# A change to a kernel

A Trainium2 kernel in raw Bass. Each change is traced through the code before it is run; then its result is given, and at the end why.

## The inputs

The reference program's inputs, by name, type and shape:

~~~text
L0_attn_a_x: float32 [8, 512, 256]
L0_attn_a_Wq: float32 [512, 256]
L0_attn_a_Wkv_down: float32 [64, 256]
L0_attn_a_Wk_up: float32 [512, 64]
L0_attn_a_Wv_up: float32 [512, 64]
L0_attn_a_Wo: float32 [256, 512]
L0_attn_b_w_qkv: float32 [256, 768]
L0_attn_b_b_qkv: float32 [768]
L0_attn_b_w_out: float32 [256, 256]
L0_attn_b_b_out: float32 [256]
L0_ffn_wqkv: float32 [2, 256, 1536]
L0_ffn_q_scale: float32 [2, 64]
L0_ffn_k_scale: float32 [2, 64]
L0_ffn_wo: float32 [2, 512, 256]
L0_ffn_ln_g: float32 [2, 256]
L0_ffn_ln_b: float32 [2, 256]
L0_ffn_w1: float32 [2, 256, 1364]
L0_ffn_b1: float32 [2, 1364]
L0_ffn_w2: float32 [2, 682, 256]
L0_ffn_b2: float32 [2, 256]
~~~

## The kernel

This version passes the check below. Parts that the changes do not touch are left out, as marked.

~~~python
from contextlib import ExitStack
import numpy as np
import concourse.bass as bass
from concourse import mybir
F32 = mybir.dt.float32
ALU = mybir.AluOpType
ACT = mybir.ActivationFunctionType
AX = mybir.AxisListType.X
P = 128
SEQS, TOKENS, DIM = 8, 512, 256
TILES = TOKENS // P
FC = DIM // P
HEADS, HD = 8, 64
INNER = HEADS * HD
PAIRS = HEADS // 2
RANK = 64
BHEADS, BHD, BROW = 16, 16, 32
GROUPS = BHEADS * BROW // P
HID = int(DIM * 4 * 2 / 3)
HC = -(-HID // P)
HLAST = HID - (HC - 1) * P
GATE_AT = 64
WLAST = GATE_AT + HLAST
UP = 2 * (HC - 1) * P + 2 * WLAST
DEPTH = 2
WINDOW = 128
EPS_LN, EPS_B = 1e-5, 1e-6
DEN_MIN, DEN_MAX = 1e-12, 2.0 ** 62
MASKED = -1e30
LOW = 3e38
EXP_TABLES = "natural_log_exp_and_others"
PLAN = [("a", 0), ("f", 0), ("f", 1), ("b", 0), ("f", 0), ("f", 1)]
UNITS = len(PLAN) * SEQS
A_PAIRS = 1
B_TILES = [(1, 0), (2,), (3,)]
BSTEPS = BHEADS // 2 * len(B_TILES)
def b_blocks(i):
    out, at = [], 0
    for t in B_TILES[i % 3]:
        out.append((t, at, P * (t + 1)))
        at += P * (t + 1)
    return out
def b_width(i):
    return sum(n for _, _, n in b_blocks(i))
B_TURNS = [([(0, 0), (1, 0)], [(0, 1), (0, 2), (1, 1), (1, 2)]),
           ([(0, 0), (0, 1), (1, 0), (1, 1)], [(0, 2), (1, 2)]),
           ([(0, 0), (0, 1), (1, 0), (1, 1)], [(0, 3), (1, 3), (0, 2), (1, 2)])]
B_OWN = [4, 2, 2]
UP_G = [(0, 1), (2, 3), (4,)]
DOWN_TILES = [0, 2, 1, 3]
UP_H = [(HC - 1, 0), (1, 2), (3, 4)]
LAST_ROWS = [slice(0, HLAST), slice(GATE_AT, WLAST)]
def up_at(kind, m):
    if m == HC - 1:
        return 2 * (HC - 1) * P, WLAST
    return m * P + ((HC - 1) * P if kind == "up_g" else 0), P
def turned_to(i, k, block):
    for half in range(2):
        if (k, block) in B_TURNS[i % 3][half]:
            return 512 * half + P * B_TURNS[i % 3][half].index((k, block))
def tile_part(k, t):
    return k // 2 * 4 + 2 * t + k % 2
def stage_of(u):
    return PLAN[u // SEQS][0]
def depth_of(u):
    return PLAN[u // SEQS][1]
STEPS = {"a": 2 * HEADS, "f": HEADS, "b": BSTEPS}
PER_OUT = {"a": 4, "f": 2, "b": 6}
ATT = [(u, k) for u in range(UNITS) for k in range(STEPS[stage_of(u)])]
FIRST_B = [stage for stage, _ in PLAN].index("b") * SEQS
def early(u, k):
    return u == FIRST_B and k < 3
def early_group(u, k):
    return u == FIRST_B and k < 6
RINGS = {"a": (6, 4), "f": (4, 2), "b": (4, 2)}
def ring_slots():
    slots, before, last = {}, {}, {}
    for n, (u, k) in enumerate(ATT):
        n_prob, n_pt = RINGS[stage_of(u)]
        if early(u, k):
            n_prob = 2
        names = {"prob": f"prob{n % n_prob}", "st": f"st{n % 4}", "pt": f"pt{n % n_pt}"}
        slots[u, k] = names
        before[u, k] = {kind: last.get(name) for kind, name in names.items()}
        for name in names.values():
            last[name] = (u, k)
    return slots, before
SLOTS, BEFORE = ring_slots()
ENGINE = {}
# ... lines 90 to 97 left out
B_COST = {"bclip": (0.08, 0.262), "bnum": (0.1, 0.21), "bguess": (0.15, 0.475), "bclose": (0.1, 0.277), "bmul": (0.45, 0.525),
          "exp": (0.64, 0.24), "mix": (0.05, 0.305)}
def cost(kind, u, i):
# ... lines 101 to 114 left out
        "pt_a": {"a": 0.59, "f": 0.57}, "pt_b": {"a": 0.65, "f": 0.5}}
    if kind in by_stage:
        return by_stage[kind][st]
    if kind in ("up_g", "gate") and i == 2:
        return {"up_g": 1.78, "gate": 0.7}[kind]
    if kind == "down":
        return 2.9 if i % 2 else 2.3
    flat = {"xt": 0.95, "qk": 3.7, "vv": 3.7, "spread": 0.93, "aq": 3.6, "lat": 2.9, "fold_q": 2.5, "fold_o": 2.5, "fold_q_c": 1.03, "fold_o_c": 1.23, "bqkv": 3.3,
            "bk": 0.65, "bq": 0.62, "proj": 1.72, "xt2": 1.0, "up_g": 3.55, "up_h": 3.55, "down": 2.85, "sel": 2.5, "fan": 0.62,
            "xt_c": 1.12, "raw": 1.9, "v_c": 1.0, "q_c": 0.57, "aq_c": 0.95, "av_c": 0.4, "bsq": 0.82,
            "bk_c": 0.5, "bq_c": 0.5, "out": 0.53, "olog": 1.12, "out_b": 0.62, "osum": 1.2,
            "gelu": 5.6, "bn_h": 1.9, "nrm_h": 1.4, "cos": 1.25, "ss": 1.65, "join": 2.8, "k_c": 0.6, "ak_c": 0.65,
            "row": 0.85, "bss": 0.6, "res": 1.2,
# ... lines 128 to 131 left out
LANDING = {"load_in": 9.0, "load_sel": 3.0, "load_out": 6.0, "load_rot": 6.0, "load_up": 12.0, "kept": 5.0, "moved": 3.2, "dup_a": 2.6, "dup_b": 2.6, "back_in": 4.0}
def paired(u, k):
    return (u, k if stage_of(u) == "b" else k | 1)
def normed_before(u):
    return max([v for v in range(u) if stage_of(v) != "f" or depth_of(v) == 0], default=-1)
def parts_of(u):
    st, n, b = stage_of(u), u // SEQS, u % SEQS
    steps, out = STEPS[st], []
    final = (lambda k, i=0: (k, u, i))
    def put(kind, i, due, *follows):
        out.append((kind, i, due, [f for f in follows if f is not None]))
    def made():
        if n == 0:
            return None
        if PLAN[n - 1][0] != "f":
            return ("res", u - SEQS, 0)
        return ("back" if PLAN[n - 1][1] == DEPTH - 1 else "res2", u - SEQS, 0)
    def used(v):
        return ("mix", v, STEPS[stage_of(v)] - 1) if v >= 0 else None
    h = u - 1.0
    if b == 0:
        old = u - 1
        put("load_in", 0, h, *([] if n == 0 else [("qk", old, 3), ("vv", old, 1)] if PLAN[n - 1][0] == "f" else
# ... lines 155 to 226 left out
        at = u + k / steps
        turned = [("turn_a", *old["prob"]), ("turn_b", *old["prob"])] if old["prob"] else []
# ... lines 229 to 289 left out
        per = PER_OUT[st]
# ... lines 291 to 310 left out
    after = lambda late: u + .9 if u == FIRST_B - 1 else u + 1 + late
# ... lines 312 to 323 left out
    put("gelu", 0, after(.5), final("gate", HC // 2 - 1), final("up_h", 0))
    for i in range(HC // 2):
        put("up_h", i, after(.6 + .1 * i), final("xt2_c"), final("gate", HC // 2 - 1))
        put("hid", i, after(.6 + .1 * i), final("up_h", i), final("gelu"))
    for i in range(TILES):
        put("down", i, after(.9), final("hid", HC // 2 - 1), ("load_up", n * SEQS, 0))
    put("res2", 0, after(.95), final("down", 3), final("bias"))
    if depth_of(u) == DEPTH - 1:
        put("back_in", 0, after(.3), final("xt2"), ("back", u - 1, 0), ("kept", u - SEQS, 0))
        put("back", 0, after(.95), final("res2"), final("back_in"))
        if u >= UNITS - SEQS:
            put("store", 0, u + 2, final("back"))
    return out
READERS = {"xt": ["xt_c"], "qk": ["raw"], "vv": ["v_c"], "spread": ["q_c", "k_c"], "aq": ["aq_c"], "lat": ["ak_c", "av_c"],
           "fold_q": ["fold_q_c"], "fold_o": ["fold_o_c"], "bqkv": ["row"], "bk": ["bk_c"], "bq": ["bq_c"], "bden": ["bclip"],
           "bdot": ["bnum"], "score": ["low", "exp"], "turn_a": ["pt_a"], "turn_b": ["pt_b"], "sel": ["olog", "osum"], "fan": ["out_b"], "xt2": ["xt2_c"],
           "up_g": ["gate"], "up_h": ["hid"], "proj": ["res"], "down": ["res2"]}
def holder_of(part):
    kind, u, i = part
    if kind == "turn_b" and stage_of(u) == "b":
        return ("turn_a", u, i)
    return (kind, u, 0) if kind in ("proj", "down") else part
NARROW = ("bk", "bq", "turn_a", "turn_b", "sel", "fan")
BANKS = 7
def rooms(part):
    kind, u, i = part
    st = stage_of(u)
    pairs, single = [(f"wide{k}", (2 * k, 2 * k + 1)) for k in range(3)], (f"bank{BANKS - 1}", (BANKS - 1,))
    if st == "a" and kind in ("score", "turn_a", "turn_b"):
        return [single] + [(f"bank{k}", (k,)) for k in range(A_PAIRS * 2, BANKS - 1)]
    if kind in NARROW and not (kind == "turn_a" and st == "b"):
        return [single]
    return pairs[:A_PAIRS] if st == "a" else pairs
def readers_of(part):
    kind, u, i = part
    last = [(r, u, 0 if kind in ("proj", "down") else i) for r in READERS[kind]]
    if kind == "turn_a" and stage_of(u) == "b":
        last.append(("pt_b", u, i))
    if kind == "score" and stage_of(u) == "f":
        last.remove(("exp", u, i))
    return last
HOP = 0.2
PATIENCE = 0.3
# ... lines 367 to 375 left out
    end, place, before = {}, {}, {}
# ... lines 377 to 451 left out
ORDER, PLACE, HELD, QUEUES = ordered()
NTH = {part: k + 1 for kind in QUEUES for k, part in enumerate(QUEUES[kind])}
def nth(kind, u, i=0):
    return NTH.get((kind, u, i), 0)
def local_span(t):
    return slice(256 * t + (P if t == 0 else 0), 256 * (t + 1))
class Gate:
    def __init__(self, eng):
        self.eng, self.seen = eng, {}
    def wait_ge(self, sem, value):
        if value > self.seen.get(id(sem), 0):
            self.seen[id(sem)] = value
            self.eng.wait_ge(sem, value)
class Signals:
    pass
SEMS = ("const zero bn_h var_h rstd_h nrm_h xt xt_c qk raw sq sin cos ss clip rn add join spread q_c k_c vv v_c "
        "load_fold fold_q fold_q_c fold_o fold_o_c aq aq_c lat ak_c av_c bqkv row bsq bv bss brow bk bk_c bq bq_c bias_b "
        "score bden bdot low inv exp wt wt_b bclip bnum bln bguess bclose binv bmul turn_a turn_b neg pt_a pt_b mix sel fan out olog oexp osum out_b load_sel "
        "proj res moved bn_f bn_f2 var_f rstd_f nrm_f bias xt2 xt2_c up_g gate gelu up_h hid down res2 back_in back store "
        "load_in load_out load_small load_up load_down load_rot dup_a dup_b rot pad_v pad_out pad_down").split()
def build(nc, d):
    stack = ExitStack()
    with stack:
        def sb(name, *shape):
            return stack.enter_context(nc.sbuf_tensor(name, [P, *shape], F32))
        S = {name: stack.enter_context(nc.semaphore("s_" + name)) for name in SEMS}
        S_X = [stack.enter_context(nc.semaphore(f"s_x{b}")) for b in range(SEQS)]
        S_SAVED = [stack.enter_context(nc.semaphore(f"s_saved{b}")) for b in range(SEQS)]
        resid = sb("resid", SEQS, TILES, DIM)
        w_in = sb("w_in", 3072)
# ... lines 482 to 484 left out
        w_down = sb("w_down", HC, DIM)
# ... lines 486 to 490 left out
        ident = sb("ident", P)
        local_mask = sb("local_mask", 2 * P)
        causal_floor = sb("causal_floor", 5 * P)
        causal_keep = sb("causal_keep", P)
# ... lines 495 to 504 left out
        hid = sb("hid", HC, TOKENS)
        raw = [sb(f"raw{s}", 2 * INNER) for s in range(2)]
        sines = [sb(f"sines{s}", 2 * INNER) for s in range(2)]
        turned = [sb(f"turned{s}", 2 * INNER) for s in range(2)]
# ... lines 509 to 512 left out
        stat_f = sb("stat_f", 112)
        st = {f"st{i}": sb(f"st{i}", 16) for i in range(4)}
        over4 = lambda a: a.rearrange("p (g n) -> p g n", g=GROUPS)
        prob = {f"prob{i}": sb(f"prob{i}", 2 * TOKENS) for i in range(4)}
        prob_t = {f"pt{i}": sb(f"pt{i}", 2 * TOKENS) for i in range(2)}
        by_head = lambda a, n: a.rearrange("p (h n) -> p h n", n=n)
        fold_wq, fold_wo = ([by_head(a[0:HD, :], DIM) for a in two_of] for two_of in (raw, sines))
        fold_wk, fold_wv = (by_head(turned[1][0:HD, at:at + 512], RANK) for at in (0, 512))
        b_hid = hid[:, :, :].rearrange("p m n -> p (m n)")
        prob["prob4"], prob["prob5"] = b_hid[:, 0:1024], b_hid[:, 1024:2048]
        prob_t["pt2"], prob_t["pt3"] = b_hid[:, 2048:3072], x_2[:, 0:1024]
        b_den = [w_up_room[:, 0:768], w_up_room[:, 768:1536], w_up_room[:, 1536:2560]]
        b_inv = [x_2[:, 0:768], x_2[:, 768:1536], b_hid[:, 2048:3072]]
        q_half, k_half = w_up_room[:, 2560:3072], x_2[:, 1536:2048]
# ... lines 527 to 529 left out
        def rows_home(u, g):
            return early_rows if early_group(u, 6 * g) else [q_rows[g % 2], k_rows[g % 2], q_half, k_half]
        def close_home(u, i):
            pair = [prob["prob2"], prob["prob3"]] if early(u, i) else [a[(nth("bguess", u, i) - 1) % 3] for a in (b_den, b_inv)]
            return [a[:, 0:2 * b_width(i)] for a in pair]
        def close_free(gate, u, i):
            if early(u, i):
                gate.wait_ge(S["bmul"], nth("bmul", u, i) - 1)
                gate.wait_ge(S["turn_a"], nth("turn_a", u - 1, STEPS["f"] - 1))
                gate.wait_ge(S["turn_b"], nth("turn_b", u - 1, STEPS["f"] - 1))
            else:
                gate.wait_ge(S["bmul"], nth("bmul", u, i) - 3)
                if u == FIRST_B:
                    gate.wait_ge(S["down"], nth("down", u - 1, TILES - 1))
                    gate.wait_ge(S["up_h"], nth("up_h", u - 1, len(UP_H) - 1))
                    gate.wait_ge(S["back"], nth("back", u - 1))
# ... lines 546 to 550 left out
        wide = {f"wide{i}": stack.enter_context(nc.psum_tensor(f"wide{i}", [P, 1024], F32)) for i in range(3)}
        o_ps = stack.enter_context(nc.psum_tensor("o_ps", [P, 512], F32))
        turn_ps = stack.enter_context(nc.psum_tensor("turn_ps", [P, 512], F32))
# ... lines 554 to 557 left out
        def rows4(a, t, lo, n):
            return a[:, :, t * P:(t + 1) * P].rearrange("p g (h e) -> p g h e", e=BROW)[:, :, :, lo:lo + n]
        def load_count(n, of):
            per = {"load_in": {"a": 1, "f": 1, "b": 2}, "load_out": {"a": 0, "f": 1, "b": 5}}[of]
            return 16 * sum(per[PLAN[k][0]] for k in range(n + 1))
        def f_count(n):
            return sum(PLAN[k][0] == "f" for k in range(n + 1))
        def resid_ready(gate, u):
            n, b = u // SEQS, u % SEQS
            if n == 0:
                gate.wait_ge(S_X[b], 16)
            elif PLAN[n - 1][0] != "f":
                gate.wait_ge(S["res"], nth("res", u - SEQS))
            elif PLAN[n - 1][1] == DEPTH - 1:
                gate.wait_ge(S["back"], nth("back", u - SEQS))
            else:
                gate.wait_ge(S["res2"], nth("res2", u - SEQS))
        low_after, low_total = {}, 0
        for _, u, i in QUEUES["low"]:
            low_total += TILES if stage_of(u) == "f" else 1
            low_after[u, i] = low_total
        def low_count(u, i):
            return low_after[u, i]
        def psum_read(pe, part):
# ... lines 582 to 584 left out
            elif kind == "aq":
                pe.wait_ge(S["aq_c"], nth("aq_c", u, i))
            elif kind == "lat":
                pe.wait_ge(S["ak_c"], nth("ak_c", u))
                pe.wait_ge(S["av_c"], nth("av_c", u))
            elif kind == "fold_q":
                pe.wait_ge(S["fold_q_c"], 1)
            elif kind == "fold_o":
                pe.wait_ge(S["fold_o_c"], 1)
            elif kind == "bqkv":
                pe.wait_ge(S["row"], nth("row", u, i))
            elif kind == "qk":
                pe.wait_ge(S["sq"], nth("raw", u, i))
# ... lines 598 to 635 left out
        def prob_free(gate, u, i):
            if BEFORE[u, i]["prob"]:
                gate.wait_ge(S["turn_a"], nth("turn_a", *BEFORE[u, i]["prob"]))
                gate.wait_ge(S["turn_b"], nth("turn_b", *BEFORE[u, i]["prob"]))
        def st_free(gate, u, i):
            if BEFORE[u, i]["st"]:
                v, j = BEFORE[u, i]["st"]
                if stage_of(v) == "b":
                    gate.wait_ge(S["exp"], nth("exp", v, j))
                else:
                    gate.wait_ge(S["wt"], nth("wt", v, j))
                if stage_of(v) == "a":
                    gate.wait_ge(S["wt_b"], nth("inv", v, j))
        def pt_free(gate, u, i):
            if BEFORE[u, i]["pt"]:
                gate.wait_ge(S["mix"], nth("mix", *paired(*BEFORE[u, i]["pt"])))
        def att_done(gate, u):
            if u >= 0:
                gate.wait_ge(S["mix"], nth("mix", u, STEPS[stage_of(u)] - 1))
        def x_t_read(gate, u):
            if u < 0:
                return
            if stage_of(u) == "a":
                gate.wait_ge(S["aq"], nth("aq", u, 1))
                gate.wait_ge(S["lat"], nth("lat", u))
            elif stage_of(u) == "b":
                gate.wait_ge(S["bqkv"], nth("bqkv", u, TILES - 1))
            else:
                gate.wait_ge(S["qk"], nth("qk", u, TILES - 1))
                gate.wait_ge(S["vv"], nth("vv", u, 1))
        def rows_free(gate, u, g):
            if g >= 2:
                gate.wait_ge(S["bdot"], nth("bdot", u, 6 * (g - 1) - 1))
            elif u > 3 * SEQS:
                gate.wait_ge(S["bdot"], nth("bdot", u - 1, 6 * (g + 3) - 1))
            elif g == 0:
                gate.wait_ge(S["join"], nth("join", u - 1, TILES - 1))
            else:
                gate.wait_ge(S["down"], nth("down", u - 1, TILES - 1))
        def heads(a):
            return a.rearrange("p (h e) -> p h e", e=HD)
        def halves(a):
            return a.rearrange("p (h u e) -> p h u e", u=2, e=HD // 2)
        def b_rows(i):
            return [slice(k * b_width(i) + at, k * b_width(i) + at + n) for k in range(2) for t, at, n in b_blocks(i)]
        def blocks(a):
            return a.rearrange("p (c n) -> p c n", n=P)
        def two(a, n):
            return a.rearrange("p (k n) -> p k n", k=2)[:, :, n]
        block = stack.enter_context(nc.Block())
        @block.tensor
        def tensor_program(eng):
            pe = Gate(eng)
            def mm(out, lhsT, rhs, start, stop):
                return eng.matmul(out, lhsT, rhs, start=start, stop=stop, skip_group_check=True)
            def tr(out, in_):
                return eng.transpose(out, in_, ident[:, :])
            pe.wait_ge(S["const"], 16 * 4)
            for part in ORDER["PE"]:
                kind, u, i = part
                s, n, b = u % 2, u // SEQS, u % SEQS
                ps = buffers.get(PLACE.get(part))
                for held in HELD.get(part, ()):
                    psum_read(pe, held)
# ... lines 700 to 735 left out
                elif kind == "aq":
                    pe.wait_ge(S["xt_c"], nth("xt_c", u))
                    pe.wait_ge(S["fold_q_c"], 1)
                    for k in range(2):
                        for c in range(FC):
                            at = c * INNER + (2 * i + k) * P
                            last = mm(ps[:, k * 512:(k + 1) * 512], w_in[:, at:at + P], x_t[:, c, 1:1 + TOKENS],
                                      c == 0, c == FC - 1)
                    last.then_inc(S["aq"], 1)
                elif kind == "lat":
                    pe.wait_ge(S["xt_c"], nth("xt_c", u))
# ... lines 747 to 750 left out
                    for t in range(TILES):
                        for c in range(FC):
                            at = 1024 + c * 2 * RANK
                            last = mm(ps[:, 512 + t * RANK:512 + (t + 1) * RANK], x_t[:, c, 1 + t * P:1 + (t + 1) * P],
                                      w_in[:, at:at + RANK], c == 0, c == FC - 1)
                    last.then_inc(S["lat"], 1)
                elif kind == "fold_q":
                    pe.wait_ge(S["load_fold"], 16 * 6)
                    for h in range(HEADS):
                        for c in range(FC):
                            at = c * INNER + h * HD
                            last = mm(ps[:, at:at + RANK], fold_wq[h // 4][:, h % 4, c * P:(c + 1) * P], fold_wk[:, h, :],
                                      True, True)
                    last.then_inc(S["fold_q"], 1)
                elif kind == "fold_o":
                    pe.wait_ge(S["load_fold"], 16 * 6)
                    for h in range(HEADS):
                        r, at = 64 * (h % 2), h // 2 * DIM
                        last = mm(ps[r:r + 64, at:at + DIM], fold_wv[:, h, :], fold_wo[h // 4][:, h % 4, :], True, True)
                    last.then_inc(S["fold_o"], 1)
                elif kind == "bqkv":
                    pe.wait_ge(S["xt_c"], nth("xt_c", u))
                    pe.wait_ge(S["load_in"], load_count(n, "load_in"))
                    for c in range(FC):
                        for lo, w in ((0, 512), (512, 256)):
                            at = c * 3 * DIM + lo
                            last = mm(ps[:, lo:lo + w], x_t[:, c, 1 + i * P:1 + (i + 1) * P], w_in[:, at:at + w],
                                      c == 0, c == FC - 1)
                    last.then_inc(S["bqkv"], 1)
                elif kind in ("bk", "bq"):
                    pe.wait_ge(S["brow"], nth("brow", u, TILES - 1))
                    src = (k_t if kind == "bk" else q_t)[s]
                    for t in range(TILES):
# ... lines 784 to 932 left out
                    last.then_inc(S[kind], 1)
                elif kind == "down":
                    pe.wait_ge(S["hid"], nth("hid", u, HC // 2 - 1))
                    pe.wait_ge(S["load_down"], 48 * f_count(n))
                    t = DOWN_TILES[i]
                    for m in range(HC - 1):
                        last = mm(ps[:, t * DIM:(t + 1) * DIM], hid[:, m, t * P:(t + 1) * P], w_down[:, m, :], m == 0, False)
                    if i % 2:
                        for t in DOWN_TILES[i - 1:i + 1]:
                            last = mm(ps[:, t * DIM:(t + 1) * DIM], hid[LAST_ROWS[t // 2], HC - 1, t * P:(t + 1) * P],
                                      w_down[LAST_ROWS[t // 2], HC - 1, :], False, True)
                    last.then_inc(S["down"], 1)
        @block.scalar
        def scalar_program(eng):
            act = Gate(eng)
            table = [None]
            def exp_tables():
                if table[0] != "exp":
                    table[0] = "exp"
                    eng.preload_act_table_set(EXP_TABLES)
            for part in ORDER["ACT"]:
# ... lines 954 to 956 left out
                if kind == "xt_c":
# ... lines 958 to 961 left out
                    eng.activation(x_t[:, 0, 1:1 + TOKENS], ps[:, 0:TOKENS], ACT.Copy)
                    eng.activation(x_t[:, 1, 1:1 + TOKENS], ps[:, TOKENS:2 * TOKENS], ACT.Copy).then_inc(S["xt_c"], 1)
                elif kind == "raw":
                    ps = wide[PLACE["qk", u, i]]
# ... lines 966 to 971 left out
                    act.wait_ge(S["bss"], nth("bss", u - 1, TILES - 1))
                    eng.activation(turned[(o - 1) % 2][:, :], ps[:, :], ACT.Square).then_inc(S["sq"], 1)
                elif kind == "v_c":
                    act.wait_ge(S["vv"], o)
                    att_done(act, u - 2)
                    eng.activation(v[s][:, 2 * i:2 * i + 2, :].rearrange("p t n -> p (t n)"),
                                   wide[PLACE["vv", u, i]][:, :], ACT.Copy).then_inc(S["v_c"], 1)
                elif kind == "q_c":
                    act.wait_ge(S["spread"], o)
# ... lines 981 to 984 left out
                elif kind == "aq_c":
                    act.wait_ge(S["aq"], o)
                    att_done(act, u - 2)
                    eng.activation(q_t[s][:, 2 * i:2 * i + 2, :].rearrange("p c n -> p (c n)"),
                                   wide[PLACE["aq", u, i]][:, :], ACT.Copy, scale=HD ** -0.5).then_inc(S["aq_c"], 1)
                elif kind == "av_c":
                    act.wait_ge(S["lat"], o)
                    att_done(act, u - 2)
                    eng.activation(v[s][:, 0, 0:TILES * RANK], wide[PLACE["lat", u, 0]][:, 512:512 + TILES * RANK], ACT.Copy
                                   ).then_inc(S["av_c"], 1)
                elif kind == "fold_q_c":
                    act.wait_ge(S["fold_q"], 1)
                    eng.activation(w_in[:, 0:FC * INNER], wide[PLACE["fold_q", u, 0]][:, :], ACT.Copy
                                   ).then_inc(S["fold_q_c"], 1)
                elif kind == "bsq":
                    act.wait_ge(S["row"], o)
                    act.wait_ge(S["bss"], o - 1)
                    act.wait_ge(S["spread"], nth("spread", u - 1, TILES - 1))
                    row = raw[(o - 1) % 2]
                    eng.activation(turned[1][:, 0:2 * DIM], row[:, 0:2 * DIM], ACT.Square).then_inc(S["bsq"], 1)
                    act.wait_ge(S["pad_v"], min(u - 3 * SEQS, 1) + 1)
                    att_done(act, u - 2)
                    eng.activation(v[s][:, i, :].rearrange("p (h e) -> p h e", e=BROW)[:, :, 0:BHD],
                                   row[:, 2 * DIM:3 * DIM].rearrange("p (h e) -> p h e", e=BHD), ACT.Copy
                                   ).then_inc(S["bv"], 1)
                elif kind == "bk_c":
                    act.wait_ge(S["bk"], o)
                    rows_free(act, u, i)
                    eng.activation(rows_home(u, i)[1], turn_ps[:, :], ACT.Copy).then_inc(S["bk_c"], 1)
                elif kind == "bq_c":
                    act.wait_ge(S["bq"], o)
                    rows_free(act, u, i)
                    eng.activation(rows_home(u, i)[0], turn_ps[:, :], ACT.Copy).then_inc(S["bq_c"], 1)
                elif kind == "bnum":
                    w = b_width(i)
# ... lines 1020 to 1093 left out
        def vector_program(eng):
            dve = Gate(eng)
            def eps_added(stat):
                var = stat[:, 64:64 + 2 * TILES].rearrange("p (t c) -> p t c", c=2)[:, :, 1]
                return eng.tensor_scalar(stat[:, 80:80 + TILES], var, EPS_LN, None, ALU.add)
            def normalised(dst, src, stat, t):
                return eng.tensor_scalar(dst, src, stat[:, 64 + 2 * t:65 + 2 * t], stat[:, 96 + t:97 + t],
                                         ALU.subtract, ALU.mult)
            for part in ORDER["DVE"]:
# ... lines 1103 to 1164 left out
                    eng.tensor_copy(k_t[s][:, 0, :], wide[PLACE["lat", u, 0]][:, 0:TOKENS]).then_inc(S["ak_c"], 1)
                elif kind == "fold_o_c":
                    dve.wait_ge(S["fold_o"], 1)
                    eng.tensor_copy(w_out[:, :], wide[PLACE["fold_o", u, 0]][:, :]).then_inc(S["fold_o_c"], 1)
                elif kind == "row":
                    row = raw[(o - 1) % 2]
                    dve.wait_ge(S["bqkv"], o)
                    dve.wait_ge(S["load_in"], load_count(n, "load_in"))
                    dve.wait_ge(S["brow"], o - 2)
                    dve.wait_ge(S["bv"], o - 2)
                    dve.wait_ge(S["sin"], nth("sin", u - 1, TILES - 1))
                    dve.wait_ge(S["cos"], nth("cos", u - 1, TILES - 1))
                    eng.tensor_tensor(row[:, 0:3 * DIM], wide[PLACE["bqkv", u, i]][:, 0:3 * DIM], qkv_bias, ALU.add
                                      ).then_inc(S["row"], 1)
                elif kind == "bss":
                    dve.wait_ge(S["bsq"], o)
                    dve.wait_ge(S["brow"], o - 2)
                    dve.wait_ge(S["rn"], nth("rn", u - 1, TILES - 1))
                    eng.tensor_reduce(ss[(o - 1) % 2][:, 0:2, :].rearrange("p z h -> p (z h)"),
                                      turned[1][:, 0:2 * DIM].rearrange("p (h e) -> p h e", e=BHD),
                                      AX, ALU.add).then_inc(S["bss"], 1)
                elif kind == "bclip":
                    w = b_width(i)
                    den, ps = close_home(u, i)[0], wide[PLACE["bden", u, i]]
                    dve.wait_ge(S["const"], 16 * 4)
                    dve.wait_ge(S["bden"], o)
                    close_free(dve, u, i)
                    at = P * (2, 1, 0)[i % 3]
                    eng.scalar_tensor_tensor(out=two(den, slice(0, w)), in0=two(ps[:, :], slice(0, w)), scalar=DEN_MAX,
                                             in1=causal_floor[:, at:at + w].unsqueeze(1).to_broadcast([P, 2, w]),
                                             op0=ALU.min, op1=ALU.max).then_inc(S["bclip"], 1)
# ... lines 1196 to 1210 left out
                        last = eng.tensor_tensor_reduce(pr[:, side], pr[:, side], inv[:, side], -1.0, -LOW, ALU.mult,
                                                        ALU.max, sm[:, 8 + c:9 + c])
                    last.then_inc(S["bmul"], 1)
                elif kind == "low" and stage_of(u) == "f":
                    pr, sm = prob[SLOTS[u, i]["prob"]], st[SLOTS[u, i]["st"]]
                    ps = wide[PLACE["score", u, i]]
                    dve.wait_ge(S["const"], 16 * 4)
                    dve.wait_ge(S["score"], nth("score", u, i))
                    prob_free(dve, u, i)
                    st_free(dve, u, i)
                    for t in range(TILES):
                        eng.tensor_tensor_reduce(pr[:, local_span(t)], ps[:, local_span(t)],
                                                 local_mask[:, P if t == 0 else 0:256], -1.0, LOW, ALU.add, ALU.min,
                                                 sm[:, t:t + 1]).then_inc(S["low"], 1)
                elif kind == "low" and stage_of(u) == "a":
# ... lines 1226 to 1228 left out
                    eng.tensor_reduce(st[SLOTS[u, step]["st"]][:, t:t + 1], buffers[PLACE["score", u, i]][:, :], AX, ALU.max,
                                      negate=True).then_inc(S["low"], 1)
                elif kind == "inv":
                    sm = st[SLOTS[u, i]["st"]]
# ... lines 1233 to 1315 left out
                elif kind == "hid":
# ... lines 1317 to 1319 left out
                    for k, m in enumerate(UP_H[i]):
# ... lines 1321 to 1323 left out
                        for rows, cols in parts:
                            last = eng.scalar_tensor_tensor(
                                out=hid[rows, m, cols], in0=ps[rows, 512 * k + cols.start:512 * k + cols.stop],
                                scalar=bias_up[rows, m:m + 1], in1=hid[rows, m, cols], op0=ALU.add, op1=ALU.mult)
                    last.then_inc(S["hid"], 1)
                elif kind == "res2":
                    dst = resid[:, b].rearrange("p t f -> p (t f)")
                    dve.wait_ge(S["down"], nth("down", u, TILES - 1))
                    dve.wait_ge(S["bias"], nth("bias", u))
                    eng.tensor_tensor(dst, wide[PLACE["down", u, 0]][:, :], dst, ALU.add).then_inc(S["res2"], 1)
        @block.gpsimd
        def gpsimd_program(eng):
            pool = Gate(eng)
            eng.memset(minus_half[:, :], -0.5)
            eng.memset(x_t[:, :, 0:1], 0.0).then_inc(S["zero"], 1)
            eng.memset(shifted[:, :, :], 0.0).then_inc(S["zero"], 1)
            pool.wait_ge(S["zero"], 2)
            for part in ORDER["POOL"]:
                kind, u, i = part
                s, n, b = u % 2, u // SEQS, u % SEQS
                o = NTH[part]
                if kind == "rstd_h":
                    pool.wait_ge(S["var_h"], o)
                    eng.tensor_tensor(stat_h[:, 96:96 + TILES], stat_h[:, 80:80 + TILES], minus_half[:, 0:TILES], ALU.pow
                                      ).then_inc(S["rstd_h"], 1)
                elif kind == "bias_b":
                    pool.wait_ge(S["nrm_h"], nth("nrm_h", u))
                    pool.wait_ge(S["load_out"], load_count(n, "load_out"))
                    eng.tensor_tensor(resid[:, b], resid[:, b], bias_row[:, :].unsqueeze(1).to_broadcast([P, TILES, DIM]),
                                      ALU.add).then_inc(S["bias_b"], 1)
                elif kind == "pad_v":
                    att_done(pool, u - 2)
# ... lines 1356 to 1393 left out
                elif kind == "brow":
# ... lines 1395 to 1403 left out
                    eng.tensor_scalar(rows4(k_t[s], i, BHD + 1, 1), one4(small[:, 1, :]), 1.0, 1.0, ALU.mult, ALU.mult
                                      ).then_inc(S["brow"], 1)
                elif kind == "wt":
                    pr, sm = prob[SLOTS[u, i]["prob"]], st[SLOTS[u, i]["st"]]
                    pool.wait_ge(S["inv"], o)
                    if stage_of(u) == "f":
                        for t in range(TILES):
# ... lines 1411 to 1415 left out
                elif kind == "rstd_f":
                    pool.wait_ge(S["var_f"], o)
                    eng.tensor_tensor(stat_f[:, 96:96 + TILES], stat_f[:, 80:80 + TILES], minus_half[:, 0:TILES], ALU.pow
                                      ).then_inc(S["rstd_f"], 1)
                elif kind == "bias":
                    pool.wait_ge(S["nrm_f"], TILES * o)
                    pool.wait_ge(S["load_small"], 16 * 9 * f_count(n))
                    eng.tensor_tensor(resid[:, b], resid[:, b], bias_row[:, :].unsqueeze(1).to_broadcast([P, TILES, DIM]),
                                      ALU.add).then_inc(S["bias"], 1)
                elif kind == "back":
                    dst = resid[:, b].rearrange("p t f -> p (t f)")
                    pool.wait_ge(S["back_in"], 16 * o)
                    pool.wait_ge(S["res2"], nth("res2", u))
                    eng.tensor_tensor(dst, dst, x_n2[:, :, :].rearrange("p t f -> p (t f)"), ALU.add
                                      ).then_inc(S["back"], 1)
        @block.sync
        def sync_program(eng):
            sp = Gate(eng)
            def dma(dst, src):
                return eng.dma_start(dst, src, allow_slow_non_contiguous=True)
            def over(a, c):
                return a.rearrange("p (c n) -> p c n", c=c)
            def rows_of(a):
                return a.rearrange("(c p) n -> p c n", p=P)
            dma(resid[:, 0], d["x"][0].rearrange("(t p) f -> p t f", p=P)).then_inc(S_X[0], 16)
            dma(ident[:, :], d["ident"]).then_inc(S["const"], 16)
            dma(local_mask[:, :], d["local_mask"]).then_inc(S["const"], 16)
            dma(causal_floor[:, :], d["causal_floor"]).then_inc(S["const"], 16)
            dma(causal_keep[:, :], d["causal_keep"]).then_inc(S["const"], 16)
            for part in ORDER["SP"]:
                kind, u, i = part
                n, b = u // SEQS, u % SEQS
                what, depth = PLAN[n]
                if kind == "load_in":
                    if n:
                        x_t_read(sp, u - 1)
                        if PLAN[n - 1][0] == "b":
                            sp.wait_ge(S["row"], nth("row", u - 1, TILES - 1))
                    if what == "a":
                        by_rows = lambda a: a.rearrange("(h e) n -> e h n", e=HD)
                        for k in range(2):
                            dma(fold_wq[k], by_rows(d["a_wq"][k * 256:k * 256 + 256])).then_inc(S["load_fold"], 16)
                        dma(fold_wk, by_rows(d["a_wk"])).then_inc(S["load_fold"], 16)
                        dma(over(w_in[:, 1024:1280], FC), rows_of(d["a_wd_t"])).then_inc(S["load_in"], 16)
                        dma(fold_wv, by_rows(d["a_wv"])).then_inc(S["load_fold"], 16)
                        for k in range(2):
                            dma(fold_wo[k], by_rows(d["a_wo_t"][k * 256:k * 256 + 256])).then_inc(S["load_fold"], 16)
                        for k in range(1, SEQS):
                            dma(resid[:, k], d["x"][k].rearrange("(t p) f -> p t f", p=P)).then_inc(S_X[k], 16)
                    elif what == "b":
                        dma(over(w_in[:, 0:FC * 3 * DIM], FC), rows_of(d["b_wqkv"])).then_inc(S["load_in"], 16)
                        dma(qkv_bias, d["b_bqkv"].unsqueeze(0).to_broadcast([P, 3 * DIM])).then_inc(S["load_in"], 16)
                    else:
                        dma(over(w_in[:, :], FC), rows_of(d["f_wqkv"][depth])).then_inc(S["load_in"], 16)
                elif kind == "load_sel":
                    sp.wait_ge(S["down"], nth("down", u - 1, TILES - 1))
                    dma(sum_rows, d["sum_rows"]).then_inc(S["load_sel"], 16)
                    dma(sum_fan, d["sum_fan"]).then_inc(S["load_sel"], 16)
                elif kind == "load_out":
                    if n:
                        sp.wait_ge(S["proj"], nth("proj", u - 1, TILES - 1))
                    if what == "b":
                        sp.wait_ge(S["pad_out"], nth("pad_out", u))
                        for j in range(4):
                            dma(over(w_out[32 * j:32 * j + BHD, :], GROUPS),
                                d["b_wout"].rearrange("(g j e) n -> j e g n", g=GROUPS, e=BHD)[j]
                                ).then_inc(S["load_out"], 16)
                        sp.wait_ge(S["bias"], nth("bias", u - 1))
                        dma(bias_row[:, :], d["b_bout"].unsqueeze(0).to_broadcast([P, DIM])).then_inc(S["load_out"], 16)
                    else:
                        dma(over(w_out[:, :], PAIRS), rows_of(d["f_wo"][depth])).then_inc(S["load_out"], 16)
                elif kind == "load_rot":
                    if PLAN[n - 1][0] != "a":
# ... lines 1489 to 1529 left out
                elif kind == "back_in":
                    sp.wait_ge(S["xt2"], nth("xt2", u))
                    sp.wait_ge(S["back"], o_before(part))
                    sp.wait_ge(S_SAVED[b], 16 if n < 3 else 32)
                    dma(x_n2[:, :, :].rearrange("p t f -> p (t f)"), d["kept"][b]).then_inc(S["back_in"], 16)
                elif kind in ("dup_a", "dup_b"):
                    half = 0 if kind == "dup_a" else 1
                    here, there = slice(64 * half, 64 * half + 64), slice(64 - 64 * half, 128 - 64 * half)
                    sp.wait_ge(S["bk_c"], nth("bk_c", u, i))
                    sp.wait_ge(S["bq_c"], nth("bq_c", u, i))
                    if i:
                        sp.wait_ge(S["bdot"], nth("bdot", u, 6 * (i - 1) + 3 * half + 2))
                    elif u > 3 * SEQS:
                        sp.wait_ge(S["bdot"], nth("bdot", u - 1, 18 + 3 * half + 2))
                    else:
                        sp.wait_ge(S["join"], nth("join", u - 1, TILES - 1))
                    if u == FIRST_B and i:
                        sp.wait_ge(S["down"], nth("down", u - 1, TILES - 1))
                        sp.wait_ge(S["back"], nth("back", u - 1))
                    q_in, k_in, q_out, k_out = rows_home(u, i)
                    dma(q_out[there, :], q_in[here, :]).then_inc(S[kind], 16)
                    dma(k_out[there, :], k_in[here, :]).then_inc(S[kind], 16)
                elif kind == "store":
                    sp.wait_ge(S["back"], nth("back", u))
                    dma(d["out"][b].rearrange("(t p) f -> p t f", p=P), resid[:, b]).then_inc(S["store"], 16)
            sp.wait_ge(S["store"], 16 * SEQS)
def o_before(part):
    return NTH[part] - 1
def constants():
    half = np.arange(0, HD, 2, dtype=np.float32)
# ... lines 1560 to 1574 left out
    sums, fan = np.zeros((GROUPS, P, BHEADS)), np.zeros((GROUPS, BHEADS, P))
# ... lines 1576 to 1585 left out
def kernel(**inputs):
# ... lines 1587 to 1598 left out
    values, gate = arrays["f_w1"][:, :, :HID], arrays["f_w1"][:, :, HID:]
# ... lines 1600 to 1607 left out
    d = {k[3:]: nc.dram_tensor(k, v.shape, F32, kind="ExternalInput").ap() for k, v in arrays.items()}
    d["out"] = nc.dram_tensor("out", (SEQS, TOKENS, DIM), F32, kind="ExternalOutput").ap()
    d["kept"] = nc.dram_tensor("kept", (SEQS, P, TILES * DIM), F32).ap()
# ... lines 1611 to 1614 left out
~~~

## The check

Each version is built for the chip and then run in the instruction-level simulator with its race detector on. The run must end, and the outputs must be finite and agree with the reference within bounds. A version can fail by a data race, a semaphore race, a deadlock, NaN or inf, wrong values, a read of memory that it has not written, or a refusal by the build. The simulator fills memory that was never written with NaN and refuses most reads of bytes that still belong to an earlier tile.

## Change 1, to the kernel above

~~~diff
--- before.py
+++ after.py
@@ -118,7 +118,7 @@
     if kind in ("up_g", "gate") and i == 2:
         return {"up_g": 1.78, "gate": 0.7}[kind]
     if kind == "down":
-        return 2.9 if i % 2 else 2.3
+        return 3.4 if i == TILES - 1 else 2.3
     flat = {"xt": 0.95, "qk": 3.7, "vv": 3.7, "spread": 0.93, "aq": 3.6, "lat": 2.9, "fold_q": 2.5, "fold_o": 2.5, "fold_q_c": 1.03, "fold_o_c": 1.23, "bqkv": 3.3,
             "bk": 0.65, "bq": 0.62, "proj": 1.72, "xt2": 1.0, "up_g": 3.55, "up_h": 3.55, "down": 2.85, "sel": 2.5, "fan": 0.62,
             "xt_c": 1.12, "raw": 1.9, "v_c": 1.0, "q_c": 0.57, "aq_c": 0.95, "av_c": 0.4, "bsq": 0.82,
@@ -145,7 +145,7 @@
             return None
         if PLAN[n - 1][0] != "f":
             return ("res", u - SEQS, 0)
-        return ("back" if PLAN[n - 1][1] == DEPTH - 1 else "res2", u - SEQS, 0)
+        return ("res2", u - SEQS, 0)
     def used(v):
         return ("mix", v, STEPS[stage_of(v)] - 1) if v >= 0 else None
     h = u - 1.0
@@ -327,12 +327,12 @@
         put("hid", i, after(.6 + .1 * i), final("up_h", i), final("gelu"))
     for i in range(TILES):
         put("down", i, after(.9), final("hid", HC // 2 - 1), ("load_up", n * SEQS, 0))
-    put("res2", 0, after(.95), final("down", 3), final("bias"))
     if depth_of(u) == DEPTH - 1:
         put("back_in", 0, after(.3), final("xt2"), ("back", u - 1, 0), ("kept", u - SEQS, 0))
-        put("back", 0, after(.95), final("res2"), final("back_in"))
-        if u >= UNITS - SEQS:
-            put("store", 0, u + 2, final("back"))
+        put("back", 0, after(.6), final("bias"), final("back_in"))
+    put("res2", 0, after(.95), final("down", 3), final("bias"), final("back"))
+    if u >= UNITS - SEQS:
+        put("store", 0, u + 2, final("res2"))
     return out
 READERS = {"xt": ["xt_c"], "qk": ["raw"], "vv": ["v_c"], "spread": ["q_c", "k_c"], "aq": ["aq_c"], "lat": ["ak_c", "av_c"],
            "fold_q": ["fold_q_c"], "fold_o": ["fold_o_c"], "bqkv": ["row"], "bk": ["bk_c"], "bq": ["bq_c"], "bden": ["bclip"],
@@ -465,7 +465,7 @@
 class Signals:
     pass
 SEMS = ("const zero bn_h var_h rstd_h nrm_h xt xt_c qk raw sq sin cos ss clip rn add join spread q_c k_c vv v_c "
-        "load_fold fold_q fold_q_c fold_o fold_o_c aq aq_c lat ak_c av_c bqkv row bsq bv bss brow bk bk_c bq bq_c bias_b "
+        "ident load_fold_q load_fold_o fold_q fold_q_c fold_o fold_o_c aq aq_c lat ak_c av_c bqkv row bsq bv bss brow bk bk_c bq bq_c bias_b "
         "score bden bdot low inv exp wt wt_b bclip bnum bln bguess bclose binv bmul turn_a turn_b neg pt_a pt_b mix sel fan out olog oexp osum out_b load_sel "
         "proj res moved bn_f bn_f2 var_f rstd_f nrm_f bias xt2 xt2_c up_g gate gelu up_h hid down res2 back_in back store "
         "load_in load_out load_small load_up load_down load_rot dup_a dup_b rot pad_v pad_out pad_down").split()
@@ -516,8 +516,8 @@
         prob = {f"prob{i}": sb(f"prob{i}", 2 * TOKENS) for i in range(4)}
         prob_t = {f"pt{i}": sb(f"pt{i}", 2 * TOKENS) for i in range(2)}
         by_head = lambda a, n: a.rearrange("p (h n) -> p h n", n=n)
-        fold_wq, fold_wo = ([by_head(a[0:HD, :], DIM) for a in two_of] for two_of in (raw, sines))
-        fold_wk, fold_wv = (by_head(turned[1][0:HD, at:at + 512], RANK) for at in (0, 512))
+        fold_wq, fold_wo = by_head(raw[0][:, :], DIM), by_head(sines[0][:, :], DIM)
+        fold_wk, fold_wv = (by_head(turned[1][:, at:at + 256], RANK) for at in (0, 256))
         b_hid = hid[:, :, :].rearrange("p m n -> p (m n)")
         prob["prob4"], prob["prob5"] = b_hid[:, 0:1024], b_hid[:, 1024:2048]
         prob_t["pt2"], prob_t["pt3"] = b_hid[:, 2048:3072], x_2[:, 0:1024]
@@ -568,8 +568,6 @@
                 gate.wait_ge(S_X[b], 16)
             elif PLAN[n - 1][0] != "f":
                 gate.wait_ge(S["res"], nth("res", u - SEQS))
-            elif PLAN[n - 1][1] == DEPTH - 1:
-                gate.wait_ge(S["back"], nth("back", u - SEQS))
             else:
                 gate.wait_ge(S["res2"], nth("res2", u - SEQS))
         low_after, low_total = {}, 0
@@ -690,7 +688,7 @@
                 return eng.matmul(out, lhsT, rhs, start=start, stop=stop, skip_group_check=True)
             def tr(out, in_):
                 return eng.transpose(out, in_, ident[:, :])
-            pe.wait_ge(S["const"], 16 * 4)
+            pe.wait_ge(S["ident"], 16)
             for part in ORDER["PE"]:
                 kind, u, i = part
                 s, n, b = u % 2, u // SEQS, u % SEQS
@@ -755,18 +753,20 @@
                                       w_in[:, at:at + RANK], c == 0, c == FC - 1)
                     last.then_inc(S["lat"], 1)
                 elif kind == "fold_q":
-                    pe.wait_ge(S["load_fold"], 16 * 6)
-                    for h in range(HEADS):
+                    pe.wait_ge(S["load_fold_q"], 16 * 2)
+                    for g in range(PAIRS):
                         for c in range(FC):
-                            at = c * INNER + h * HD
-                            last = mm(ps[:, at:at + RANK], fold_wq[h // 4][:, h % 4, c * P:(c + 1) * P], fold_wk[:, h, :],
-                                      True, True)
+                            for j in (0, 1):
+                                r, at = slice(64 * j, 64 * j + 64), 512 * j + (c * PAIRS + g) * RANK
+                                last = mm(ps[:, at:at + RANK], fold_wq[r, g, c * P:(c + 1) * P], fold_wk[r, g, :],
+                                          True, True)
                     last.then_inc(S["fold_q"], 1)
                 elif kind == "fold_o":
-                    pe.wait_ge(S["load_fold"], 16 * 6)
-                    for h in range(HEADS):
-                        r, at = 64 * (h % 2), h // 2 * DIM
-                        last = mm(ps[r:r + 64, at:at + DIM], fold_wv[:, h, :], fold_wo[h // 4][:, h % 4, :], True, True)
+                    pe.wait_ge(S["load_fold_o"], 16 * 2)
+                    for g in range(PAIRS):
+                        for r in (0, 64):
+                            last = mm(ps[r:r + 64, g * DIM:(g + 1) * DIM], fold_wv[r:r + 64, g, :], fold_wo[r:r + 64, g, :],
+                                      True, True)
                     last.then_inc(S["fold_o"], 1)
                 elif kind == "bqkv":
                     pe.wait_ge(S["xt_c"], nth("xt_c", u))
@@ -936,9 +936,9 @@
                     pe.wait_ge(S["load_down"], 48 * f_count(n))
                     t = DOWN_TILES[i]
                     for m in range(HC - 1):
-                        last = mm(ps[:, t * DIM:(t + 1) * DIM], hid[:, m, t * P:(t + 1) * P], w_down[:, m, :], m == 0, False)
-                    if i % 2:
-                        for t in DOWN_TILES[i - 1:i + 1]:
+                        last = mm(ps[:, t * DIM:(t + 1) * DIM], hid[:, m, t * P:(t + 1) * P], w_down[:, m, :], m == 0 and t % 2 == 0, False)
+                    if i == TILES - 1:
+                        for t in DOWN_TILES:
                             last = mm(ps[:, t * DIM:(t + 1) * DIM], hid[LAST_ROWS[t // 2], HC - 1, t * P:(t + 1) * P],
                                       w_down[LAST_ROWS[t // 2], HC - 1, :], False, True)
                     last.then_inc(S["down"], 1)
@@ -994,8 +994,12 @@
                                    ).then_inc(S["av_c"], 1)
                 elif kind == "fold_q_c":
                     act.wait_ge(S["fold_q"], 1)
-                    eng.activation(w_in[:, 0:FC * INNER], wide[PLACE["fold_q", u, 0]][:, :], ACT.Copy
-                                   ).then_inc(S["fold_q_c"], 1)
+                    for j in (0, 1):
+                        last = eng.activation(
+                            w_in[:, 0:FC * INNER].rearrange("p (m j r) -> p m j r", j=2, r=RANK)[:, :, j, :],
+                            wide[PLACE["fold_q", u, 0]][:, 512 * j:512 * j + 512].rearrange("p (m r) -> p m r", r=RANK),
+                            ACT.Copy)
+                    last.then_inc(S["fold_q_c"], 1)
                 elif kind == "bsq":
                     act.wait_ge(S["row"], o)
                     act.wait_ge(S["bss"], o - 1)
@@ -1186,7 +1190,7 @@
                 elif kind == "bclip":
                     w = b_width(i)
                     den, ps = close_home(u, i)[0], wide[PLACE["bden", u, i]]
-                    dve.wait_ge(S["const"], 16 * 4)
+                    dve.wait_ge(S["const"], 16 * 3)
                     dve.wait_ge(S["bden"], o)
                     close_free(dve, u, i)
                     at = P * (2, 1, 0)[i % 3]
@@ -1214,7 +1218,7 @@
                 elif kind == "low" and stage_of(u) == "f":
                     pr, sm = prob[SLOTS[u, i]["prob"]], st[SLOTS[u, i]["st"]]
                     ps = wide[PLACE["score", u, i]]
-                    dve.wait_ge(S["const"], 16 * 4)
+                    dve.wait_ge(S["const"], 16 * 3)
                     dve.wait_ge(S["score"], nth("score", u, i))
                     prob_free(dve, u, i)
                     st_free(dve, u, i)
@@ -1330,6 +1334,7 @@
                     dst = resid[:, b].rearrange("p t f -> p (t f)")
                     dve.wait_ge(S["down"], nth("down", u, TILES - 1))
                     dve.wait_ge(S["bias"], nth("bias", u))
+                    dve.wait_ge(S["back"], nth("back", u))
                     eng.tensor_tensor(dst, wide[PLACE["down", u, 0]][:, :], dst, ALU.add).then_inc(S["res2"], 1)
         @block.gpsimd
         def gpsimd_program(eng):
@@ -1425,7 +1430,7 @@
                 elif kind == "back":
                     dst = resid[:, b].rearrange("p t f -> p (t f)")
                     pool.wait_ge(S["back_in"], 16 * o)
-                    pool.wait_ge(S["res2"], nth("res2", u))
+                    pool.wait_ge(S["bias"], nth("bias", u))
                     eng.tensor_tensor(dst, dst, x_n2[:, :, :].rearrange("p t f -> p (t f)"), ALU.add
                                       ).then_inc(S["back"], 1)
         @block.sync
@@ -1438,10 +1443,7 @@
             def rows_of(a):
                 return a.rearrange("(c p) n -> p c n", p=P)
             dma(resid[:, 0], d["x"][0].rearrange("(t p) f -> p t f", p=P)).then_inc(S_X[0], 16)
-            dma(ident[:, :], d["ident"]).then_inc(S["const"], 16)
-            dma(local_mask[:, :], d["local_mask"]).then_inc(S["const"], 16)
-            dma(causal_floor[:, :], d["causal_floor"]).then_inc(S["const"], 16)
-            dma(causal_keep[:, :], d["causal_keep"]).then_inc(S["const"], 16)
+            dma(ident[:, :], d["ident"]).then_inc(S["ident"], 16)
             for part in ORDER["SP"]:
                 kind, u, i = part
                 n, b = u // SEQS, u % SEQS
@@ -1452,16 +1454,16 @@
                         if PLAN[n - 1][0] == "b":
                             sp.wait_ge(S["row"], nth("row", u - 1, TILES - 1))
                     if what == "a":
-                        by_rows = lambda a: a.rearrange("(h e) n -> e h n", e=HD)
-                        for k in range(2):
-                            dma(fold_wq[k], by_rows(d["a_wq"][k * 256:k * 256 + 256])).then_inc(S["load_fold"], 16)
-                        dma(fold_wk, by_rows(d["a_wk"])).then_inc(S["load_fold"], 16)
+                        dma(fold_wq, rows_of(d["a_wq"])).then_inc(S["load_fold_q"], 16)
+                        dma(fold_wk, rows_of(d["a_wk"])).then_inc(S["load_fold_q"], 16)
                         dma(over(w_in[:, 1024:1280], FC), rows_of(d["a_wd_t"])).then_inc(S["load_in"], 16)
-                        dma(fold_wv, by_rows(d["a_wv"])).then_inc(S["load_fold"], 16)
-                        for k in range(2):
-                            dma(fold_wo[k], by_rows(d["a_wo_t"][k * 256:k * 256 + 256])).then_inc(S["load_fold"], 16)
+                        dma(fold_wv, rows_of(d["a_wv"])).then_inc(S["load_fold_o"], 16)
+                        dma(fold_wo, rows_of(d["a_wo_t"])).then_inc(S["load_fold_o"], 16)
                         for k in range(1, SEQS):
                             dma(resid[:, k], d["x"][k].rearrange("(t p) f -> p t f", p=P)).then_inc(S_X[k], 16)
+                        dma(local_mask[:, :], d["local_mask"]).then_inc(S["const"], 16)
+                        dma(causal_floor[:, :], d["causal_floor"]).then_inc(S["const"], 16)
+                        dma(causal_keep[:, :], d["causal_keep"]).then_inc(S["const"], 16)
                     elif what == "b":
                         dma(over(w_in[:, 0:FC * 3 * DIM], FC), rows_of(d["b_wqkv"])).then_inc(S["load_in"], 16)
                         dma(qkv_bias, d["b_bqkv"].unsqueeze(0).to_broadcast([P, 3 * DIM])).then_inc(S["load_in"], 16)
@@ -1550,7 +1552,7 @@
                     dma(q_out[there, :], q_in[here, :]).then_inc(S[kind], 16)
                     dma(k_out[there, :], k_in[here, :]).then_inc(S[kind], 16)
                 elif kind == "store":
-                    sp.wait_ge(S["back"], nth("back", u))
+                    sp.wait_ge(S["res2"], nth("res2", u))
                     dma(d["out"][b].rearrange("(t p) f -> p t f", p=P), resid[:, b]).then_inc(S["store"], 16)
             sp.wait_ge(S["store"], 16 * SEQS)
 def o_before(part):
~~~

### Trace

1. The diff in order.
 - `cost`: "down" costs change to 2.3, with 3.4 for i == 3.
 - `made()`: always names "res2" after an f stage.
 - f part of `parts_of`: "back" moves ahead of "res2" and follows bias and back_in; res2 also follows back; store follows res2.
 - `SEMS`: load_fold goes; ident, load_fold_q and load_fold_o come.
 - `fold_*` views: now 128 partitions of raw[0], sines[0] and turned[1][0:512].
 - `resid_ready`: loses the back branch.
 - PE: opening wait becomes ident; fold_q and fold_o loop over row halves; "down" start flags and closing loop change.
 - ACT: fold_q_c becomes two strided copies.
 - DVE: two const waits fall to 48; res2 gains a back wait.
 - POOL: back waits for bias in place of res2.
 - : of the four const DMAs only ident stays ahead of the loop; four fold DMAs; three const DMAs after the resid loads; store waits for res2.

2. Costs only steer `ordered`. `nth("down", u, TILES - 1)` already needed i = 3 last, and the old `if i % 2` needed i = 0 before 1. The new code also needs i = 0 before i = 2. All four have the same due time and follows and are put in order 0 to 3; the sort itself lies in the omitted `ordered`.

3. Does `final("back")` name a missing part for depth-0 units? Yes: u = 8 has no "back". The passing code already did this: back_in at u = 16 follows `("back", u - 1, 0)`, and u = 15 has depth 0. So a missing follow is tolerated. At run time `nth("back", 8)` is 0, and `Gate.wait_ge` skips values not above 0.

4. Order of the residual sum at u = 16, b = 0. POOL bias adds bias_row to resid[0] and increments bias. back waits for back_in 16 and bias `nth("bias", 16)`; that wait matters because Pool instructions are no barrier between cores, and it is a full semaphore wait. back adds x_n2 and increments back. res2 waits for down, bias and back, then adds PSUM. Each pair of writers of resid[0] is ordered. The sum has the same terms in another fp32 order, a rounding difference.

5. Did any wait on back stand for res2? `resid_ready` now waits for res2, which comes after back, so both writes are covered. Store waits for res2 as well. `close_free` and `dup_a` wait for back at FIRST_B; they guard x_2 and w_up areas beside down and up_h waits, and back remains the last reader of x_n2, so the protection is the same. back_in waits for xt2, `o_before` of back and S_SAVED; none changed. kept[b] is rewritten at n = 4: its data come after res of n = 3, which needs resid_ready, hence res2(16+b), hence back, hence back_in. The chain stands. The x_n2 rewrite in nrm_f is omitted; its wait on back, if that is what it holds, gets met earlier only.

6. Can the new order lock up? Waits of back are bias and back_in; both are follows. Waits of res2 are down, bias, back; all follows. Store waits for res2, a follow. back_in needs xt2 from PE, not res2. No cycle arises from the printed edges, and back no longer depends on down.

7. "down" PSUM, tile columns t*256: tiles 0 and 1 are bank 0 of the pair, tiles 2 and 3 bank 1. i = 0: t = 0, m = 0 has start True and clears bank 0's bits, then overwrites; m = 1..4 add. i = 1: t = 2 does likewise in bank 1. i = 2: t = 1, m = 0 has start False. Does it add stale data? Its columns 256:512 were cleared by tile 0's start and nothing has written them since, so it overwrites, as the Trainium skill's PSUM page states for a clear bit. i = 3: t = 3 likewise. Tile 0's sum is not cleared meanwhile, which matters since its last chunk now comes after tile 1 begins. Then tiles 0, 2, 1, 3 get chunk 5 with start False onto set bits and add. HID = 682, HLAST = 42, so rows 0:42 serve tiles 0, 1 and rows 64:106 serve tiles 2, 3. Row tile 0 writes bank 0 only, row tile 64 bank 1 only; concurrent row tiles never share a bank. The `last` of tile 3 carries the increment, and matmuls finish in program order.

8. Fold layout. raw[0] is 1024 columns, viewed [128, 4, 256]; rows_of puts row c*128 + p at (p, c), so head 2g + j sits at rows 64j, index g. wk fills turned[1] columns 0:256 and wv 256:512, each [128, 4, 64]. Shapes match the 512-row sources used before by `by_rows`.

9. fold_q, first trip g = 0, c = 0: j = 0 writes ps columns 0:64, j = 1 writes 512:576. Last, g = 3, c = 1: 448:512 and 960:1024. Row tile 0 stays in bank 0 and row tile 64 in bank 1. Every matmul is start True and complete, so cleared bits harm nothing. fold_q_c: w_in index m*128 + j*64 + r with m = 4c + g equals c*512 + (2g + j)*64 + r, the old place. Its increment rides the second copy; ScalarE is strict FIFO, and xt_c has the same shape of two copies.

10. fold_o: r = 0 and r = 64 write one bank, g*256, on partitions 0:64 and 64:128. Different row tiles in one bank: is that a collision? The PSUM page quotes the vendor against different row tiles in one bank, yet the measured error is per bank × quadrant, and it says different quadrants may be accessed together; these tiles use quadrants 0-1 and 2-3. Bit clearing by start is also per quadrant, and nothing accumulates. The operands start at 64 with K = 64, as the row tile needs. The strict reading leaves a residue of doubt.

11. Loads. load_fold_q counts two DMAs, wait 32; load_fold_o two, wait 32. Both are full counts. fold_q's stationary and moving operands are the two q loads; fold_o's are the two o loads. Later writes of raw[0], sines[0] and turned[1] belong to f units, behind qk, which PE finishes after the folds. Names: 108 listed before with 16 more for S_X and S_SAVED, 124, now 126.

12. const now ends at 48. Printed waits are PE (now ident), bclip and low, all adjusted. A 64 wait left in an omitted line would hang, but none is printed. ident is read only through `tr`, after its own wait. causal_keep's reader is omitted; bclip's const wait precedes the close chain on DVE.

13. Weighing. The riskiest new access is tile 1 and 3 starting without a clear; `m == 0 and t % 2 == 0` with DOWN_TILES order 0, 2, 1, 3 closes it. Next is fold_o's two row tiles in one bank, closed by disjoint quadrants. No printed line yields a failure, so the forecast is a pass, with small weight on a bank conflict or an unseen const wait.

Verdict before the run: it passes the check (chance of passing: 83 in 100).

### Result

The version passed the check. It also gave the right result on a Trainium2 chip.

## Why change 1 passed

A near version failed with a data race:

~~~text
PsumBankConflict: PSUM bank conflict (core 0): PE WRITE(wide0) and the earlier PE WRITE(wide0) both use PSUM bank 1, partitions 0-31, and nothing orders them: the earlier instruction is PE instruction #10 and engine PE is only synchronized with PE instructions through #8. PSUM collision: two Tensor Engine matmuls from different row tiles (stationary operands at SBUF partitions 64 and 0, tiling mode 64x128) write the same PSUM bank quadrant (partitions 0-127 and 0-127) without ordering. The PE array runs different row tiles of one tiling mode concurrently; on trn2 this is NRT error 1004 (PSUM_COLLISION) at 4 or more fp32 columns per matmul and silently wrong sums at 1-2 columns.
[cut]
~~~

From that version to this one:

~~~diff
--- before.py
+++ after.py
@@ -758,7 +758,6 @@
                         for c in range(FC):
                             for j in (0, 1):
-                                r, half = slice(64 * j, 64 * j + 64), (c + j) % 2
-                                at = half * INNER + (2 * g + j) * HD
-                                last = mm(ps[:, at:at + RANK], fold_wq[r, g, half * P:(half + 1) * P], fold_wk[r, g, :],
+                                r, at = slice(64 * j, 64 * j + 64), 512 * j + (c * PAIRS + g) * RANK
+                                last = mm(ps[:, at:at + RANK], fold_wq[r, g, c * P:(c + 1) * P], fold_wk[r, g, :],
                                           True, True)
                     last.then_inc(S["fold_q"], 1)
@@ -996,6 +995,10 @@
                 elif kind == "fold_q_c":
                     act.wait_ge(S["fold_q"], 1)
-                    eng.activation(w_in[:, 0:FC * INNER], wide[PLACE["fold_q", u, 0]][:, :], ACT.Copy
-                                   ).then_inc(S["fold_q_c"], 1)
+                    for j in (0, 1):
+                        last = eng.activation(
+                            w_in[:, 0:FC * INNER].rearrange("p (m j r) -> p m j r", j=2, r=RANK)[:, :, j, :],
+                            wide[PLACE["fold_q", u, 0]][:, 512 * j:512 * j + 512].rearrange("p (m r) -> p m r", r=RANK),
+                            ACT.Copy)
+                    last.then_inc(S["fold_q_c"], 1)
                 elif kind == "bsq":
                     act.wait_ge(S["row"], o)
~~~

The place most likely to break is `fold_q`. Its two row halves, `slice(64 * j, 64 * j + 64)`, are different row tiles (64 rows by 128 columns), and each writes all 128 output partitions, so no quadrant separates them.

`at = 512 * j + (c * PAIRS + g) * RANK` keeps them apart: j = 0 writes columns 0 to 511, bank 0 of `wide0`, and j = 1 writes 512 to 1023, bank 1. The strided copies in `fold_q_c` put the columns back in order.

In the near version `half` is `(c + j) % 2`. At g = 0, c = 0, j = 1 it writes column 576, bank 1. At c = 1, j = 0 it writes column 512, also bank 1, from row 0. The message fits: bank 1 of `wide0`, stationary operands at partitions 64 and 0, mode 64x128. These two matmuls are likely the pair; the message gives only the earlier one's id, #10.

The deciding rule is in the message and on the Trainium skill's PSUM page: different row tiles of one tiling mode must not write one bank and quadrant unordered. Before the change every fold operand started at row 0 (`a[0:HD, :]`), so there was one row tile. The near version's effect on a chip is not run.

The trace in hindsight. The forecast was right. Step 9 decided it: row tile 0 in bank 0, row tile 64 in bank 1. Step 13 ranked the `down` start flags and `fold_o` as riskiest and did not name `fold_q`.

Step 11 is false twice. "108 listed before with 16 more for S_X and S_SAVED, 124, now 126": the list holds 106, so 122, now 124. "Later writes of raw[0], sines[0] and turned[1] belong to f units": in b units `row` also writes `raw` and `bsq` writes `turned[1]`.

The doubt in step 10 about `fold_o` settles: its tiles write partitions 0-63 and 64-127, and the chip gave the right result. Step 4 gives a reason that does not fit: "that wait matters because Pool instructions are no barrier between cores". `bias` and `back` both run over all 128 partitions of `resid[:, b]` from partition 0, so each core reads back only partitions that it wrote itself. Steps 2, 5, 11 and 12 rested partly on left-out lines.

To carry over. When small matmuls are split into row halves that run as separate row tiles, list for each half the PSUM bank and output quadrants it writes, and check that no two halves share both without ordering.
